# A change to a kernel

A Trainium2 kernel in raw Bass. Each change is traced through the code before it is run; then its result is given, and at the end why.

## The inputs

From the reference program:

~~~python
kernel_name = 'mk_conv_attn_hybrid_d2_conv_nchw128_r4_dfda26'
~~~

The reference program's inputs, by name, type and shape:

~~~text
x: float32 [4, 32, 16, 16]
L0_conv_in_gamma: float32 [32]
L0_conv_in_beta: float32 [32]
L0_conv_wq: float32 [32, 32]
L0_conv_bq: float32 [32]
L0_conv_wk: float32 [32, 32]
L0_conv_bk: float32 [32]
L0_conv_wv: float32 [32, 32]
L0_conv_bv: float32 [32]
L0_conv_wo: float32 [32, 32]
L0_conv_bo: float32 [32]
L0_conv_w_cbr: float32 [32, 32]
L0_conv_b_cbr: float32 [32]
L0_conv_g_cbr: float32 [32]
L0_conv_be_cbr: float32 [32]
L1_ffn_gate_w: float32 [16, 32]
L1_ffn_gate_b: float32 [16]
L1_ffn_weight1: float32 [16, 33, 128]
L1_ffn_weight2: float32 [16, 129, 32]
~~~

## The kernel

This version passes the check below.

~~~python
from contextlib import ExitStack
import numpy as np
import concourse.bass as bass
from concourse import mybir
F32 = mybir.dt.float32
ALU = mybir.AluOpType
ACT = mybir.ActivationFunctionType
AX = mybir.AxisListType
B, C, N = 4, 32, 256
P = B * C
J = N // P
E, H, K = 16, 128, 8
EP = 32
GE = P // C
NG = E // GE
EPS = 1e-5
TAKEN = -3.0e38
WARM = [14, 0, 8, 6, 2, 2, 6, 12, 4, 2, 4, 6, 0]
VEC = ["in_gamma", "in_beta", "bq", "bk", "bv", "bo", "g_cbr", "be_cbr", "gate_b"]
MAT = ["wv", "woT", "wcT"]
CON = ["ident", "center", "mean", "block", "gateT"]
def hybrid_block(nc, xv, wqk, mats, bcb, cons, masks, w1, w2, rows, out):
    with ExitStack() as ctx:
        def sb(name, shape):
            return ctx.enter_context(nc.sbuf_tensor(name, shape, F32))
        names = """x_in wqk_in wvo_in ident_in cons_in masks_in w1_in w2_in rows_in bcbr_in out_done
            eps_set hdiag_zero qm_zero
            stats agg lnv rstd xcen_ready xn_ready
            prod1_mm prod1_ready vmat0_ready prod2_mm prod2_ready bias1_mm bias1_ready xres_ready
            q_mm k_mm q_ready k_ready v_mm vu_ready vo_ready
            s_mm max_ready exp_ready pt_mm pt_dve pt_act pv_mm pv0_mm rsum_ready
            onu_ready ono_ready u_mm o_mm ustats uagg lnu urstd ucen_ready uaff y_ready
            yc_mm ysq_ready yvar_ready lny yrstd_ready xt_ready g_mm g_ready xc_mm xc_ready
            tc_mm tsq_ready tcs_ready var_mm raw_mm lnt trstd_ready logits_ready
            x2c_ready x2t_mm x2t_ready top_ready negmax_ready gexp_ready taken_ready
            wm_ready grec_ready wt_mm wt_dve wt_act pool_mm rep_ready rept_mm pool_ready h_mm h_ready
            z_mm zsel_ready zsum_ready z_ready f_mm final_dve final_act"""
        s = {n: ctx.enter_context(nc.semaphore(n)) for n in names.split()}
        ps = ctx.enter_context(nc.psum_tensor("ps", [P, 8, 512], F32))
        xvec = sb("xvec", [P, N + len(VEC)])
        xs = xvec[:, 0:N]
        qkv = sb("qkv", [P, 2, P])
        mat = sb("mat", [P, len(MAT), P])
        con = sb("con", [P, len(CON), P])
        v = {n: xvec[:, N + i:N + i + 1] for i, n in enumerate(VEC)}
        m = {n: mat[:, i, :] for i, n in enumerate(MAT)} | {"wqT": qkv[:, 0, :], "wkT": qkv[:, 1, :]}
        c = {n: con[:, i, :] for i, n in enumerate(CON)}
        msk = sb("msk", [P, E * B + GE])
        w1s = sb("w1s", [P, NG, H])
        w2s = sb("w2s", [P, E, C])
        row = sb("row", [E, 4, P])
        bcbr = sb("bcbr", [P, P])
        idle = nc.const_aps.tensor(1.0, [P, 2 * P], mybir.dt.bfloat16)
        eps = sb("eps", [P, 1])
        lnv, lnu, lny, lnt = sb("lnv", [P, 1]), sb("lnu", [P, 1]), sb("lny", [P, J, B]), sb("lnt", [P, N])
        bst, bag = sb("bst", [P, 6]), sb("bag", [P, 2])
        rstd, xcen = sb("rstd", [P, 1]), sb("xcen", [P, N])
        xn = sb("xn", [P, N])
        prod1 = sb("prod1", [P, P])
        vmat = sb("vmat", [P, 2, P])
        bias1 = sb("bias1", [P, 1])
        xres = sb("xres", [P, N])
        qm = sb("qm", [P, B, N])
        k = sb("k", [P, N])
        vt = sb("vt", [P, J, B, 2 * C])
        nmx, rsum = sb("nmx", [P, B, J]), sb("rsum", [P, J, B])
        prob = sb("prob", [P, B, J, N])
        pt = sb("pt", [P, B, J, N])
        rs = sb("rs", [P, J, B])
        on = sb("on", [P, 2, J, P])
        ubst, ubag = sb("ubst", [P, J, 6]), sb("ubag", [P, 2])
        urstd, ucen = sb("urstd", [P, 1]), sb("ucen", [P, J, P])
        uaff = sb("uaff", [P, N])
        y = sb("y", [P, N])
        ysq = sb("ysq", [P, J, B, C])
        yvar, yrstd = sb("yvar", [P, J, B]), sb("yrstd", [P, J, B])
        xt = sb("xt", [P, J, B, C])
        gbd = sb("gbd", [P, P])
        xc = sb("xc", [P, N])
        tsq, tcs = sb("tsq", [P, N]), sb("tcs", [P, N])
        trstd, logit = sb("trstd", [P, N]), sb("logit", [P, N])
        x2c = sb("x2c", [P, N])
        x2t = sb("x2t", [P, J, B, C])
        top, negmax, gsum, grec = sb("top", [P, K]), sb("negmax", [P, 1]), sb("gsum", [P, 1]), sb("grec", [P, 1])
        gexp, taken, wm = sb("gexp", [P, N]), sb("taken", [P, N]), sb("wm", [P, N])
        wt = sb("wt", [P, J, B, EP])
        rep = sb("rep", [P, GE, C])
        pooled = sb("pooled", [P, NG, GE, B])
        hdiag = sb("hdiag", [P, NG, P])
        zsel, zsum = sb("zsel", [P, GE, C]), sb("zsum", [P, C])
        zbd = sb("zbd", [P, B, C])
        fin = sb("fin", [P, N])
        def bank(i, n=512, at=0):
            return ps[:, i, at:at + n]
        def img(t, b):
            return t[b * C:(b + 1) * C, :]
        def chunk(t, j):
            return t[:, j * P:(j + 1) * P]
        Q, KK = bank(4, N), bank(5, N)
        PROD1, PROD2, BIAS1 = bank(6, 2 * P), bank(3, P), bank(2, 1)
        V = bank(7).rearrange("p (i k b c) -> p i k b c", i=J, k=2, b=B)
        O = ps[:, 0:J, 0:B * 2 * C].rearrange("p j (b c) -> p j b c", b=B)
        U, OO = ps[:, 2:2 + J, 0:P], bank(4, N)
        YC = ps[:, 4:4 + J, 0:P].rearrange("p j (b c) -> p j b c", b=B)
        G, XC, TC = bank(2, P), bank(6, N), bank(7, N)
        T = ps[:, 0:J, 0:P]
        VAR, RAW, X2T = bank(5, N), bank(4, N), bank(6, N)
        WT = ps[:, 5:5 + J, 0:P]
        POOL, REPT, Z = bank(4, C), bank(6, P), bank(7, GE * C)
        HH = [bank(2, E * B // 2), bank(5, E * B // 2)]
        block = ctx.enter_context(nc.Block())
        @block.sync
        def _(sp):
            sp.dma_start(xvec[:, :], xv).then_inc(s["x_in"], 16)
            sp.dma_start(mat[:, :, :], mats).then_inc(s["wvo_in"], 16)
            sp.dma_start(qkv[:, :, :], wqk).then_inc(s["wqk_in"], 16)
            sp.dma_start(con[:, :, :], cons).then_inc(s["cons_in"], 16)
            sp.dma_start(bcbr[:, :], bcb).then_inc(s["bcbr_in"], 16)
            sp.dma_start(row[:, :, :], rows).then_inc(s["rows_in"], 16)
            sp.dma_start(msk[:, :], masks).then_inc(s["masks_in"], 16)
            sp.dma_start(w1s[:, :, :], w1).then_inc(s["w1_in"], 16)
            sp.dma_start(w2s[:, :, :], w2).then_inc(s["w2_in"], 16)
            sp.wait_ge(s["final_dve"], 1)
            sp.dma_start(out[:, 0:P], fin[:, 0:P]).then_inc(s["out_done"], 16)
            sp.wait_ge(s["out_done"], 32)
        @block.gpsimd
        def _(pool):
            nc.gpsimd.memset(eps[:, :], EPS).then_inc(s["eps_set"], 1)
            nc.gpsimd.memset(qm[:, :, :], 0.0).then_inc(s["qm_zero"], 1)
            nc.gpsimd.memset(hdiag[:, :, :], 0.0).then_inc(s["hdiag_zero"], 1)
            pool.wait_ge(s["trstd_ready"], 1)
            pool.wait_ge(s["tcs_ready"], 1)
            nc.gpsimd.tensor_tensor(x2c[:, :], tcs[:, :], trstd[:, :], ALU.mult).then_inc(s["x2c_ready"], 1)
        @block.scalar
        def _(act):
            nc.scalar.preload_act_table_set("natural_log_exp_and_others")
            def rsqrt(dst, var, log, logged, done):
                nc.scalar.activation(log, var, ACT.Ln, bias=eps[:, :]).then_inc(logged, 1)
                act.wait_ge(logged, 1)
                nc.scalar.activation(dst, log, ACT.Exp, scale=-0.5).then_inc(done, 1)
            act.wait_ge(s["eps_set"], 1)
            act.wait_ge(s["agg"], 1)
            rsqrt(rstd[:, :], bag[:, 1:2], lnv[:, :], s["lnv"], s["rstd"])
            act.wait_ge(s["prod1_mm"], 1)
            nc.scalar.copy(prod1[:, :], PROD1[:, 0:P]).then_inc(s["prod1_ready"], 1)
            nc.scalar.copy(vmat[:, 0, :], PROD1[:, P:2 * P]).then_inc(s["vmat0_ready"], 1)
            act.wait_ge(s["k_mm"], 1)
            nc.scalar.activation(k[:, :], KK, ACT.Identity, bias=v["bk"]).then_inc(s["k_ready"], 1)
            act.wait_ge(s["prod2_mm"], 1)
            nc.scalar.copy(vmat[:, 1, :], PROD2).then_inc(s["prod2_ready"], 1)
            act.wait_ge(s["bias1_mm"], 1)
            nc.scalar.activation(bias1[:, :], BIAS1, ACT.Identity, bias=v["bo"]).then_inc(s["bias1_ready"], 1)
            act.wait_ge(s["bias1_ready"], 1)
            nc.scalar.activation(xres[:, :], xs[:, :], ACT.Identity, bias=bias1[:, :]).then_inc(s["xres_ready"], 1)
            for b in range(B):
                act.wait_ge(s["max_ready"], b + 1)
                for j in range(J):
                    nc.scalar.activation(prob[:, b, j, :], bank(b, N, j * N), ACT.Exp, bias=nmx[:, b, j:j + 1],
                                         accum_out=rsum[:, j, b:b + 1]).then_inc(s["exp_ready"], 1)
                if b == 0:
                    act.wait_ge(s["vu_ready"], 1)
                    nc.scalar.copy(vt[:, :, :, 0:C], V[:, :, 0, :, :]).then_inc(s["vo_ready"], 1)
            act.wait_ge(s["pt_mm"], B)
            nc.scalar.copy(pt[:, B - 1, :, :].rearrange("p i n -> p (i n)"), bank(4 + B - 1)).then_inc(s["pt_act"], 1)
            act.wait_ge(s["uagg"], 1)
            rsqrt(urstd[:, :], ubag[:, 1:2], lnu[:, :], s["lnu"], s["urstd"])
            for j in range(J):
                act.wait_ge(s["yc_mm"], j + 1)
                nc.scalar.activation(ysq[:, j, :, :], YC[:, j, :, :], ACT.Square, scale=float(C) ** -0.5)\
                    .then_inc(s["ysq_ready"], 1)
            act.wait_ge(s["yvar_ready"], J)
            rsqrt(yrstd[:, :, :], yvar[:, :, :], lny[:, :, :], s["lny"], s["yrstd_ready"])
            act.wait_ge(s["xc_mm"], 1)
            nc.scalar.copy(xc[:, :], XC).then_inc(s["xc_ready"], 1)
            act.wait_ge(s["tc_mm"], 1)
            nc.scalar.activation(tsq[:, :], TC, ACT.Square).then_inc(s["tsq_ready"], 1)
            act.wait_ge(s["var_mm"], 1)
            rsqrt(trstd[:, :], VAR, lnt[:, :], s["lnt"], s["trstd_ready"])
            act.wait_ge(s["negmax_ready"], 1)
            nc.scalar.activation(gexp[:, :], logit[:, :], ACT.Exp, bias=negmax[:, :],
                                 accum_out=gsum[:, :]).then_inc(s["gexp_ready"], 1)
            act.wait_ge(s["x2t_mm"], 1)
            nc.scalar.copy(x2t[:, :, :, :].rearrange("p j b c -> p (j b c)"), X2T).then_inc(s["x2t_ready"], 1)
            act.wait_ge(s["wt_mm"], 2)
            nc.scalar.copy(wt[:, 1, :, :].rearrange("p b e -> p (b e)"), WT[:, 1, :]).then_inc(s["wt_act"], 1)
            nc.scalar.preload_act_table(ACT.Gelu)
            act.wait_ge(s["hdiag_zero"], 1)
            hd = hdiag[:, :, :]
            for half in range(2):
                act.wait_ge(s["h_mm"], half + 1)
                place = bass.AP(hd.tensor, hd.offset + half * (NG // 2) * (P + GE),
                                [list(hd.ap[0]), [P + GE, NG // 2], [1, GE], [EP, B]])
                nc.scalar.activation(place, HH[half].rearrange("p (g e b) -> p g e b", e=GE, b=B),
                                     ACT.Gelu).then_inc(s["h_ready"], 1)
            act.wait_ge(s["f_mm"], 2)
            nc.scalar.copy(fin[:, P:2 * P], T[:, 1, :]).then_inc(s["final_act"], 1)
            act.wait_ge(s["final_act"], 1)
            act.dma_start(out[:, P:2 * P], fin[:, P:2 * P]).then_inc(s["out_done"], 16)
        @block.vector
        def _(dve):
            dve.wait_ge(s["x_in"], 16)
            nc.vector.bn_stats(bst[:, :], xs[:, :]).then_inc(s["stats"], 1)
            dve.wait_ge(s["stats"], 1)
            nc.vector.bn_aggr(bag[:, :], bst[:, :]).then_inc(s["agg"], 1)
            dve.wait_ge(s["agg"], 1)
            nc.vector.tensor_scalar(xcen[:, :], xs[:, :], bag[:, 0:1], v["in_gamma"],
                                    ALU.subtract, ALU.mult).then_inc(s["xcen_ready"], 1)
            dve.wait_ge(s["xcen_ready"], 1)
            dve.wait_ge(s["rstd"], 1)
            nc.vector.tensor_scalar(xn[:, :], xcen[:, :], rstd[:, :], v["in_beta"],
                                    ALU.mult, ALU.add).then_inc(s["xn_ready"], 1)
            dve.wait_ge(s["q_mm"], 1)
            dve.wait_ge(s["qm_zero"], 1)
            for b in range(B):
                nc.vector.tensor_scalar(img(qm[:, b, :], b), img(Q, b), img(v["bq"], b), float(C) ** -0.5,
                                        ALU.add, ALU.mult).then_inc(s["q_ready"], 1)
            def take_max(b):
                dve.wait_ge(s["s_mm"], b + 1)
                nc.vector.tensor_reduce(nmx[:, b, :], bank(b).rearrange("p (j m) -> p j m", j=J),
                                        AX.X, ALU.max, negate=True).then_inc(s["max_ready"], 1)
            def take_pt(b):
                dve.wait_ge(s["pt_mm"], b + 1)
                nc.vector.tensor_copy(pt[:, b, :, :].rearrange("p i n -> p (i n)"), bank(4 + b))\
                    .then_inc(s["pt_dve"], 1)
            take_max(0)
            dve.wait_ge(s["v_mm"], 1)
            dve.wait_ge(s["bcbr_in"], 16)
            nc.vector.tensor_tensor(vt[:, :, :, C:2 * C], V[:, :, 1, :, :],
                                    bcbr[:, :].rearrange("p (b c) -> p b c", b=B).unsqueeze(1)
                                    .to_broadcast([P, J, B, C]), ALU.add).then_inc(s["vu_ready"], 1)
            take_max(1)
            take_max(2)
            take_pt(0)
            take_max(3)
            take_pt(1)
            take_pt(2)
            dve.wait_ge(s["exp_ready"], J * B)
            nc.vector.reciprocal(rs[:, :, :], rsum[:, :, :]).then_inc(s["rsum_ready"], 1)
            dve.wait_ge(s["rsum_ready"], 1)
            def normalise(kind, j):
                return nc.vector.tensor_tensor(on[:, kind, j, :].rearrange("p (b c) -> p b c", b=B),
                                               O[:, j, :, kind * C:(kind + 1) * C],
                                               rs[:, j, :].unsqueeze(2).to_broadcast([P, B, C]), ALU.mult)
            dve.wait_ge(s["pv0_mm"], 1)
            normalise(1, 0).then_inc(s["onu_ready"], 1)
            dve.wait_ge(s["pv_mm"], B)
            normalise(1, 1).then_inc(s["onu_ready"], 1)
            for j in range(J):
                normalise(0, j).then_inc(s["ono_ready"], 1)
            for j in range(J):
                dve.wait_ge(s["u_mm"], j + 1)
                nc.vector.bn_stats(ubst[:, j, :], U[:, j, :]).then_inc(s["ustats"], 1)
            dve.wait_ge(s["ustats"], J)
            nc.vector.bn_aggr(ubag[:, :], ubst[:, :, :].rearrange("p j s -> p (j s)")).then_inc(s["uagg"], 1)
            dve.wait_ge(s["uagg"], 1)
            nc.vector.tensor_scalar(ucen[:, :, :], U, ubag[:, 0:1], v["g_cbr"],
                                    ALU.subtract, ALU.mult).then_inc(s["ucen_ready"], 1)
            dve.wait_ge(s["ucen_ready"], 1)
            dve.wait_ge(s["urstd"], 1)
            nc.vector.tensor_scalar(uaff[:, :], ucen[:, :, :].rearrange("p j n -> p (j n)"), urstd[:, :],
                                    v["be_cbr"], ALU.mult, ALU.add).then_inc(s["uaff"], 1)
            dve.wait_ge(s["uaff"], 1)
            dve.wait_ge(s["o_mm"], 1)
            nc.vector.scalar_tensor_tensor(y[:, :], uaff[:, :], 0.0, OO, ALU.max, ALU.add)\
                .then_inc(s["y_ready"], 1)
            for j in range(J):
                dve.wait_ge(s["ysq_ready"], j + 1)
                nc.vector.tensor_reduce(yvar[:, j, :], ysq[:, j, :, :], AX.X, ALU.add)\
                    .then_inc(s["yvar_ready"], 1)
            dve.wait_ge(s["yrstd_ready"], 1)
            nc.vector.tensor_tensor(xt[:, :, :, :], YC, yrstd[:, :, :].unsqueeze(3).to_broadcast([P, J, B, C]),
                                    ALU.mult).then_inc(s["xt_ready"], 1)
            dve.wait_ge(s["g_mm"], 1)
            dve.wait_ge(s["cons_in"], 16)
            nc.vector.tensor_tensor(gbd[:, :], G, c["block"], ALU.mult).then_inc(s["g_ready"], 1)
            dve.wait_ge(s["tsq_ready"], 1)
            nc.vector.tensor_copy(tcs[:, :], TC).then_inc(s["tcs_ready"], 1)
            dve.wait_ge(s["trstd_ready"], 1)
            dve.wait_ge(s["raw_mm"], 1)
            nc.vector.tensor_tensor(logit[:, :], RAW, trstd[:, :], ALU.mult).then_inc(s["logits_ready"], 1)
            dve.wait_ge(s["logits_ready"], 1)
            nc.vector.max(top[:, :], logit[:, :]).then_inc(s["top_ready"], 1)
            dve.wait_ge(s["top_ready"], 1)
            nc.vector.scalar_tensor_tensor(negmax[:, :], top[:, 0:1], v["gate_b"], v["gate_b"], ALU.add,
                                           ALU.subtract, reverse1=True).then_inc(s["negmax_ready"], 1)
            nc.vector.match_replace(taken[:, :], top[:, :], logit[:, :], TAKEN).then_inc(s["taken_ready"], 1)
            dve.wait_ge(s["taken_ready"], 1)
            dve.wait_ge(s["gexp_ready"], 1)
            nc.vector.scalar_tensor_tensor(wm[:, :], taken[:, :], TAKEN, gexp[:, :],
                                           ALU.is_equal, ALU.mult).then_inc(s["wm_ready"], 1)
            nc.vector.reciprocal(grec[:, :], gsum[:, :]).then_inc(s["grec_ready"], 1)
            dve.wait_ge(s["wt_mm"], 1)
            nc.vector.tensor_copy(wt[:, 0, :, :].rearrange("p b e -> p (b e)"), WT[:, 0, :])\
                .then_inc(s["wt_dve"], 1)
            dve.wait_ge(s["pool_mm"], 1)
            dve.wait_ge(s["grec_ready"], 1)
            nc.vector.tensor_scalar(rep[:, :, :], POOL.unsqueeze(1).to_broadcast([P, GE, C]), grec[:, :], None,
                                    ALU.mult).then_inc(s["rep_ready"], 1)
            dve.wait_ge(s["rept_mm"], 1)
            dve.wait_ge(s["masks_in"], 16)
            nc.vector.tensor_tensor(pooled[:, :, :, :],
                                    REPT.rearrange("p (b e) -> p b e", b=B)[:, :, 0:E]
                                    .rearrange("p b (g e) -> p g e b", g=NG),
                                    msk[:, 0:E * B].rearrange("p (g e b) -> p g e b", g=NG, e=GE),
                                    ALU.mult).then_inc(s["pool_ready"], 1)
            dve.wait_ge(s["z_mm"], 1)
            nc.vector.scalar_tensor_tensor(zsel[:, :, :], Z.rearrange("p (e c) -> p e c", e=GE), grec[:, :],
                                           msk[:, E * B:].unsqueeze(2).to_broadcast([P, GE, C]),
                                           ALU.mult, ALU.mult).then_inc(s["zsel_ready"], 1)
            dve.wait_ge(s["zsel_ready"], 1)
            nc.vector.tensor_reduce(zsum[:, :], zsel[:, :, :].rearrange("p e c -> p c e"), AX.X, ALU.add)\
                .then_inc(s["zsum_ready"], 1)
            dve.wait_ge(s["zsum_ready"], 1)
            nc.vector.tensor_tensor(zbd[:, :, :], zsum[:, :].unsqueeze(1).to_broadcast([P, B, C]),
                                    c["block"].rearrange("p (b c) -> p b c", b=B), ALU.mult)\
                .then_inc(s["z_ready"], 1)
            dve.wait_ge(s["f_mm"], 1)
            nc.vector.tensor_copy(fin[:, 0:P], T[:, 0, :]).then_inc(s["final_dve"], 1)
        @block.tensor
        def _(pe):
            mm = nc.tensor.matmul
            def keep_warm(n, at=3):
                for _ in range(n):
                    mm(bank(at, 2 * P), idle[:, 0:P], idle, start=True, stop=True)
            keep_warm(WARM[0], at=0)
            pe.wait_ge(s["wvo_in"], 16)
            pe.wait_ge(s["x_in"], 16)
            mm(PROD1[:, 0:P], m["woT"], m["wv"], start=True, stop=True)
            mm(PROD1[:, P:2 * P], m["wv"], m["woT"], start=True, stop=True).then_inc(s["prod1_mm"], 1)
            keep_warm(WARM[12], at=0)
            mm(BIAS1, m["woT"], v["bv"], start=True, stop=True).then_inc(s["bias1_mm"], 1)
            pe.wait_ge(s["xn_ready"], 1)
            pe.wait_ge(s["wqk_in"], 16)
            mm(KK, m["wkT"], xn[:, :], start=True, stop=True).then_inc(s["k_mm"], 1)
            mm(Q, m["wqT"], xn[:, :], start=True, stop=True).then_inc(s["q_mm"], 1)
            pe.wait_ge(s["prod1_ready"], 1)
            mm(PROD2, prod1[:, :], m["wcT"], start=True, stop=True).then_inc(s["prod2_mm"], 1)
            pe.wait_ge(s["vmat0_ready"], 1)
            pe.wait_ge(s["prod2_ready"], 1)
            for i in range(J):
                last = mm(V[:, i, :, :, :].rearrange("p k b c -> p (k b c)"), chunk(xn, i),
                          vmat[:, :, :].rearrange("p k c -> p (k c)"), start=True, stop=True)
            last.then_inc(s["v_mm"], 1)
            def scores(b):
                pe.wait_ge(s["q_ready"], b + 1)
                for j in range(J):
                    last = mm(bank(b, N, j * N), chunk(qm[:, b, :], j), k[:, :], start=True, stop=True)
                last.then_inc(s["s_mm"], 1)
            def transposes(b):
                pe.wait_ge(s["exp_ready"], J * (b + 1))
                for j in range(J):
                    for i in range(J):
                        last = nc.tensor.transpose(bank(4 + b, P, i * N + j * P), chunk(prob[:, b, j, :], i),
                                                   c["ident"])
                last.then_inc(s["pt_mm"], 1)
            def attend(b):
                if b < B - 1:
                    pe.wait_ge(s["pt_dve"], b + 1)
                else:
                    pe.wait_ge(s["pt_act"], 1)
                for j in range(J):
                    for i in range(J):
                        last = mm(O[:, j, b, :], chunk(pt[:, b, i, :], j), vt[:, i, b, :],
                                  start=(i == 0), stop=(i == J - 1))
                    if b == B - 1 and j == 0:
                        last.then_inc(s["pv0_mm"], 1)
                last.then_inc(s["pv_mm"], 1)
            pe.wait_ge(s["k_ready"], 1)
            scores(0)
            scores(1)
            pe.wait_ge(s["bias1_ready"], 1)
            scores(2)
            pe.wait_ge(s["cons_in"], 16)
            transposes(0)
            scores(3)
            transposes(1)
            pe.wait_ge(s["vo_ready"], 1)
            attend(0)
            transposes(2)
            attend(1)
            transposes(3)
            pe.wait_ge(s["xres_ready"], 1)
            for j in range(J):
                mm(U[:, j, :], m["wcT"], chunk(xres, j), start=True, stop=False, skip_group_check=True)
            attend(2)
            attend(3)
            for j in range(J):
                mm(chunk(OO, j), c["ident"], chunk(xres, j), start=(j == 0), stop=False, skip_group_check=True)
                pe.wait_ge(s["onu_ready"], j + 1)
                mm(U[:, j, :], on[:, 1, j, :], c["ident"], start=False, stop=True,
                   skip_group_check=True).then_inc(s["u_mm"], 1)
            for j in range(J):
                pe.wait_ge(s["ono_ready"], j + 1)
                last = mm(chunk(OO, j), on[:, 0, j, :], c["ident"], start=False, stop=True,
                          skip_group_check=True)
            last.then_inc(s["o_mm"], 1)
            keep_warm(WARM[2], at=5)
            pe.wait_ge(s["y_ready"], 1)
            for j in range(J):
                mm(YC[:, j, :, :].rearrange("p b c -> p (b c)"), chunk(y, j), c["center"],
                   start=True, stop=True).then_inc(s["yc_mm"], 1)
            mm(TC, c["center"], y[:, :], start=True, stop=False, skip_group_check=True)
            for j in range(J):
                mm(T[:, j, :], c["ident"], chunk(y, j), start=True, stop=False, skip_group_check=True)
            keep_warm(WARM[3])
            pe.wait_ge(s["xt_ready"], 1)
            xtj = [xt[:, j, :, :].rearrange("p b c -> p (b c)") for j in range(J)]
            for j in range(J):
                last = nc.tensor.transpose(chunk(XC, j), xtj[j], c["ident"])
            last.then_inc(s["xc_mm"], 1)
            for j in range(J):
                last = mm(G, xtj[j], xtj[j], start=(j == 0), stop=(j == J - 1))
            last.then_inc(s["g_mm"], 1)
            keep_warm(WARM[4])
            pe.wait_ge(s["g_ready"], 1)
            pe.wait_ge(s["xc_ready"], 1)
            mm(TC, gbd[:, :], xc[:, :], start=False, stop=True, skip_group_check=True).then_inc(s["tc_mm"], 1)
            keep_warm(WARM[5])
            pe.wait_ge(s["tsq_ready"], 1)
            mm(VAR, c["mean"], tsq[:, :], start=True, stop=True).then_inc(s["var_mm"], 1)
            pe.wait_ge(s["tcs_ready"], 1)
            mm(RAW, c["gateT"], tcs[:, :], start=True, stop=True).then_inc(s["raw_mm"], 1)
            for j in range(J):
                mm(T[:, j, :], gbd[:, :], chunk(xc, j), start=False, stop=False, skip_group_check=True)
            pe.wait_ge(s["rows_in"], 16)
            mm(HH[0], row[:, 0, :], row[:, 2, 0:E * B // 2], start=True, stop=False, skip_group_check=True)
            mm(Z, row[:, 3, :], row[:, 1, 0:C].unsqueeze(1).to_broadcast([E, GE, C]), start=True,
               stop=False, skip_group_check=True)
            keep_warm(WARM[6])
            pe.wait_ge(s["x2c_ready"], 1)
            for j in range(J):
                last = nc.tensor.transpose(chunk(X2T, j), chunk(x2c, j), c["ident"])
            last.then_inc(s["x2t_mm"], 1)
            keep_warm(WARM[7])
            pe.wait_ge(s["x2t_ready"], 1)
            pe.wait_ge(s["wm_ready"], 1)
            for j in range(J):
                nc.tensor.transpose(WT[:, j, :], chunk(wm, j), c["ident"]).then_inc(s["wt_mm"], 1)
            keep_warm(WARM[8])
            pe.wait_ge(s["wt_dve"], 1)
            pe.wait_ge(s["wt_act"], 1)
            pe.wait_ge(s["x2t_ready"], 1)
            for b in range(B):
                for j in range(J):
                    last = mm(img(POOL, b), wt[:, j, b, :], x2t[:, j, b, :], start=(j == 0), stop=(j == J - 1))
            last.then_inc(s["pool_mm"], 1)
            mm(HH[1], row[:, 0, :], row[:, 2, E * B // 2:E * B], start=True, stop=False, skip_group_check=True)
            keep_warm(WARM[9])
            pe.wait_ge(s["rep_ready"], 1)
            nc.tensor.transpose(REPT, rep[:, :, :].rearrange("p g c -> p (g c)"), c["ident"])\
                .then_inc(s["rept_mm"], 1)
            keep_warm(WARM[9])
            pe.wait_ge(s["pool_ready"], 1)
            pe.wait_ge(s["w1_in"], 16)
            for g in range(NG):
                half, at = g // (NG // 2), g % (NG // 2) * GE * B
                last = mm(HH[half][:, at:at + GE * B], w1s[:, g, :],
                          pooled[:, g, :, :].rearrange("p e b -> p (e b)"),
                          start=False, stop=True, skip_group_check=True)
                if g % (NG // 2) == NG // 2 - 1:
                    last.then_inc(s["h_mm"], 1)
            keep_warm(WARM[10])
            pe.wait_ge(s["w2_in"], 16)
            for g in range(NG):
                pe.wait_ge(s["h_ready"], g // (NG // 2) + 1)
                last = mm(Z, hdiag[:, g, :], w2s[:, g * GE:(g + 1) * GE, :].rearrange("p e c -> p (e c)"),
                          start=False, stop=(g == NG - 1), skip_group_check=True)
            last.then_inc(s["z_mm"], 1)
            keep_warm(WARM[11])
            pe.wait_ge(s["z_ready"], 1)
            for j in range(J):
                mm(T[:, j, :], zbd[:, :, :].rearrange("p b c -> p (b c)"), chunk(wm, j),
                   start=False, stop=True, skip_group_check=True).then_inc(s["f_mm"], 1)
def kernel(**inputs):
    import concourse.bacc as bacc
    from concourse.bass_utils import run_bass_kernel_spmd
    a = {n: np.asarray(t) for n, t in inputs.items()}
    f = np.float32
    def tiled(t):
        return np.tile(t, B)
    def diagonal(t):
        d = np.zeros((B, C, B, t.shape[1]), f)
        for b in range(B):
            d[b, :, b, :] = t
        return d.reshape(P, -1)
    L = "L0_conv_"
    gate_b = np.zeros(EP, f)
    gate_b[:E] = a["L1_ffn_gate_b"]
    cols = [a[L + n] for n in VEC[:-1]] + [gate_b]
    vecs = np.stack([tiled(t) for t in cols], axis=1)
    gateT = np.zeros((C, EP), f)
    gateT[:, :E] = a["L1_ffn_gate_w"].T
    xv = np.concatenate([a["x"].reshape(P, N), vecs], axis=1)
    wqk = np.stack([diagonal(a[L + "wq"].T), diagonal(a[L + "wk"].T)], axis=1)
    mats = np.stack([diagonal(t) for t in (a[L + "wv"], a[L + "wo"].T, a[L + "w_cbr"].T)], axis=1)
    blk = diagonal(np.ones((C, C), f))
    cons = np.stack([np.eye(P, dtype=f), np.eye(P, dtype=f) - blk / f(C), blk / f(C), blk,
                     diagonal(gateT)], axis=1)
    masks = np.zeros((P, E * B + GE), f)
    masks[:, :E * B] = np.broadcast_to(np.eye(GE, dtype=f)[:, None, None, :, None],
                                     (GE, C, NG, GE, B)).reshape(P, E * B)
    for b in range(B):
        masks[b * EP:b * EP + E, E * B:] = np.tile(np.eye(GE, dtype=f), (NG, 1))
    w1, w2 = a["L1_ffn_weight1"], a["L1_ffn_weight2"]
    w1g = np.ascontiguousarray(w1[:, :C, :].reshape(NG, GE, C, H).transpose(1, 2, 0, 3).reshape(P, NG, H))
    w2g = np.ascontiguousarray(w2[:, :H, :].transpose(1, 0, 2))
    rows = np.zeros((E, 4, P), f)
    rows[:, 0, :] = w1[:, C, :]
    rows[:, 1, :C] = w2[:, H, :]
    rows[:, 2, :E * B] = np.repeat(np.eye(E, dtype=f), B, axis=1)
    for b in range(B):
        rows[:, 3, b * EP:b * EP + E] = np.eye(E, dtype=f)
    arrays = {"xv": xv, "wqk": wqk, "mats": mats,
              "bcb": np.tile(a[L + "b_cbr"], (P, B)), "cons": cons,
              "masks": masks, "w1": w1g, "w2": w2g, "rows": rows}
    nc = bacc.Bacc("TRN2", target_bir_lowering=False, num_devices=1)
    args = [nc.dram_tensor(n, t.shape, F32, kind="ExternalInput").ap() for n, t in arrays.items()]
    args.append(nc.dram_tensor("out", (P, N), F32, kind="ExternalOutput").ap())
    hybrid_block(nc, *args)
    r = run_bass_kernel_spmd(nc, [arrays], core_ids=[0])
    return r.results[0]["out"].reshape(B, C, 16, 16)
~~~

## The check

Each version is built for the chip and then run in the instruction-level simulator with its race detector on. The run must end, and the outputs must be finite and agree with the reference within bounds. A version can fail by a data race, a semaphore race, a deadlock, NaN or inf, wrong values, a read of memory that it has not written, or a refusal by the build. The simulator fills memory that was never written with NaN and refuses most reads of bytes that still belong to an earlier tile.

## Change 1, to the kernel above

~~~diff
--- before.py
+++ after.py
@@ -15,7 +15,7 @@
 NG = E // GE
 EPS = 1e-5
 TAKEN = -3.0e38
-WARM = [14, 0, 8, 6, 2, 2, 6, 12, 4, 2, 4, 6, 0]
+WARM = [14, 0, 6, 4, 0, 0, 6, 12, 4, 2, 1, 6, 0]
 VEC = ["in_gamma", "in_beta", "bq", "bk", "bv", "bo", "g_cbr", "be_cbr", "gate_b"]
 MAT = ["wv", "woT", "wcT"]
 CON = ["ident", "center", "mean", "block", "gateT"]
@@ -29,10 +29,10 @@
             prod1_mm prod1_ready vmat0_ready prod2_mm prod2_ready bias1_mm bias1_ready xres_ready
             q_mm k_mm q_ready k_ready v_mm vu_ready vo_ready
             s_mm max_ready exp_ready pt_mm pt_dve pt_act pv_mm pv0_mm rsum_ready
-            onu_ready ono_ready u_mm o_mm ustats uagg lnu urstd ucen_ready uaff y_ready
+            onu_ready ono_ready u_mm o_mm ustats uagg lnu urstd ucen_ready uaff urelu y_ready
             yc_mm ysq_ready yvar_ready lny yrstd_ready xt_ready g_mm g_ready xc_mm xc_ready
             tc_mm tsq_ready tcs_ready var_mm raw_mm lnt trstd_ready logits_ready
-            x2c_ready x2t_mm x2t_ready top_ready negmax_ready gexp_ready taken_ready
+            x2c_ready x2t_mm x2t_ready top_ready negmax_ready gexp_ready gsum_ready taken_ready
             wm_ready grec_ready wt_mm wt_dve wt_act pool_mm rep_ready rept_mm pool_ready h_mm h_ready
             z_mm zsel_ready zsum_ready z_ready f_mm final_dve final_act"""
         s = {n: ctx.enter_context(nc.semaphore(n)) for n in names.split()}
@@ -51,7 +51,7 @@
         row = sb("row", [E, 4, P])
         bcbr = sb("bcbr", [P, P])
         idle = nc.const_aps.tensor(1.0, [P, 2 * P], mybir.dt.bfloat16)
-        eps = sb("eps", [P, 1])
+        eps = sb("eps", [P, P])
         lnv, lnu, lny, lnt = sb("lnv", [P, 1]), sb("lnu", [P, 1]), sb("lny", [P, J, B]), sb("lnt", [P, N])
         bst, bag = sb("bst", [P, 6]), sb("bag", [P, 2])
         rstd, xcen = sb("rstd", [P, 1]), sb("xcen", [P, N])
@@ -70,7 +70,7 @@
         on = sb("on", [P, 2, J, P])
         ubst, ubag = sb("ubst", [P, J, 6]), sb("ubag", [P, 2])
         urstd, ucen = sb("urstd", [P, 1]), sb("ucen", [P, J, P])
-        uaff = sb("uaff", [P, N])
+        uaff = sb("uaff", [P, J, P])
         y = sb("y", [P, N])
         ysq = sb("ysq", [P, J, B, C])
         yvar, yrstd = sb("yvar", [P, J, B]), sb("yrstd", [P, J, B])
@@ -82,6 +82,7 @@
         x2c = sb("x2c", [P, N])
         x2t = sb("x2t", [P, J, B, C])
         top, negmax, gsum, grec = sb("top", [P, K]), sb("negmax", [P, 1]), sb("gsum", [P, 1]), sb("grec", [P, 1])
+        gcopy = sb("gcopy", [P, N])
         gexp, taken, wm = sb("gexp", [P, N]), sb("taken", [P, N]), sb("wm", [P, N])
         wt = sb("wt", [P, J, B, EP])
         rep = sb("rep", [P, GE, C])
@@ -101,10 +102,10 @@
         V = bank(7).rearrange("p (i k b c) -> p i k b c", i=J, k=2, b=B)
         O = ps[:, 0:J, 0:B * 2 * C].rearrange("p j (b c) -> p j b c", b=B)
         U, OO = ps[:, 2:2 + J, 0:P], bank(4, N)
-        YC = ps[:, 4:4 + J, 0:P].rearrange("p j (b c) -> p j b c", b=B)
-        G, XC, TC = bank(2, P), bank(6, N), bank(7, N)
+        YC = ps[:, 5:5 + J, 0:P].rearrange("p j (b c) -> p j b c", b=B)
+        G, XC, TC = bank(2, P), bank(4, N), [bank(7, P), bank(3, P)]
         T = ps[:, 0:J, 0:P]
-        VAR, RAW, X2T = bank(5, N), bank(4, N), bank(6, N)
+        VAR, RAW, X2T = [bank(5, P), bank(2, P)], bank(4, N), bank(6, N)
         WT = ps[:, 5:5 + J, 0:P]
         POOL, REPT, Z = bank(4, C), bank(6, P), bank(7, GE * C)
         HH = [bank(2, E * B // 2), bank(5, E * B // 2)]
@@ -128,14 +129,14 @@
             nc.gpsimd.memset(eps[:, :], EPS).then_inc(s["eps_set"], 1)
             nc.gpsimd.memset(qm[:, :, :], 0.0).then_inc(s["qm_zero"], 1)
             nc.gpsimd.memset(hdiag[:, :, :], 0.0).then_inc(s["hdiag_zero"], 1)
-            pool.wait_ge(s["trstd_ready"], 1)
-            pool.wait_ge(s["tcs_ready"], 1)
+            pool.wait_ge(s["trstd_ready"], J)
+            pool.wait_ge(s["tcs_ready"], J)
             nc.gpsimd.tensor_tensor(x2c[:, :], tcs[:, :], trstd[:, :], ALU.mult).then_inc(s["x2c_ready"], 1)
         @block.scalar
         def _(act):
             nc.scalar.preload_act_table_set("natural_log_exp_and_others")
             def rsqrt(dst, var, log, logged, done):
-                nc.scalar.activation(log, var, ACT.Ln, bias=eps[:, :]).then_inc(logged, 1)
+                nc.scalar.activation(log, var, ACT.Ln, bias=eps[:, 0:1]).then_inc(logged, 1)
                 act.wait_ge(logged, 1)
                 nc.scalar.activation(dst, log, ACT.Exp, scale=-0.5).then_inc(done, 1)
             act.wait_ge(s["eps_set"], 1)
@@ -144,10 +145,10 @@
             act.wait_ge(s["prod1_mm"], 1)
             nc.scalar.copy(prod1[:, :], PROD1[:, 0:P]).then_inc(s["prod1_ready"], 1)
             nc.scalar.copy(vmat[:, 0, :], PROD1[:, P:2 * P]).then_inc(s["vmat0_ready"], 1)
+            act.wait_ge(s["prod2_mm"], 1)
+            nc.scalar.copy(vmat[:, 1, :], PROD2).then_inc(s["prod2_ready"], 1)
             act.wait_ge(s["k_mm"], 1)
             nc.scalar.activation(k[:, :], KK, ACT.Identity, bias=v["bk"]).then_inc(s["k_ready"], 1)
-            act.wait_ge(s["prod2_mm"], 1)
-            nc.scalar.copy(vmat[:, 1, :], PROD2).then_inc(s["prod2_ready"], 1)
             act.wait_ge(s["bias1_mm"], 1)
             nc.scalar.activation(bias1[:, :], BIAS1, ACT.Identity, bias=v["bo"]).then_inc(s["bias1_ready"], 1)
             act.wait_ge(s["bias1_ready"], 1)
@@ -157,30 +158,42 @@
                 for j in range(J):
                     nc.scalar.activation(prob[:, b, j, :], bank(b, N, j * N), ACT.Exp, bias=nmx[:, b, j:j + 1],
                                          accum_out=rsum[:, j, b:b + 1]).then_inc(s["exp_ready"], 1)
-                if b == 0:
+                if b == 0 and j == J - 1:
                     act.wait_ge(s["vu_ready"], 1)
                     nc.scalar.copy(vt[:, :, :, 0:C], V[:, :, 0, :, :]).then_inc(s["vo_ready"], 1)
             act.wait_ge(s["pt_mm"], B)
             nc.scalar.copy(pt[:, B - 1, :, :].rearrange("p i n -> p (i n)"), bank(4 + B - 1)).then_inc(s["pt_act"], 1)
             act.wait_ge(s["uagg"], 1)
             rsqrt(urstd[:, :], ubag[:, 1:2], lnu[:, :], s["lnu"], s["urstd"])
+            act.wait_ge(s["urstd"], 1)
+            act.wait_ge(s["ucen_ready"], 1)
+            nc.scalar.activation(uaff[:, 1, :], ucen[:, 1, :], ACT.Relu, scale=urstd[:, :],
+                                 bias=v["be_cbr"]).then_inc(s["urelu"], 1)
             for j in range(J):
                 act.wait_ge(s["yc_mm"], j + 1)
                 nc.scalar.activation(ysq[:, j, :, :], YC[:, j, :, :], ACT.Square, scale=float(C) ** -0.5)\
                     .then_inc(s["ysq_ready"], 1)
             act.wait_ge(s["yvar_ready"], J)
             rsqrt(yrstd[:, :, :], yvar[:, :, :], lny[:, :, :], s["lny"], s["yrstd_ready"])
-            act.wait_ge(s["xc_mm"], 1)
+            act.wait_ge(s["xc_mm"], J)
             nc.scalar.copy(xc[:, :], XC).then_inc(s["xc_ready"], 1)
             act.wait_ge(s["tc_mm"], 1)
-            nc.scalar.activation(tsq[:, :], TC, ACT.Square).then_inc(s["tsq_ready"], 1)
-            act.wait_ge(s["var_mm"], 1)
-            rsqrt(trstd[:, :], VAR, lnt[:, :], s["lnt"], s["trstd_ready"])
+            nc.scalar.activation(chunk(tsq, 0), TC[0], ACT.Square).then_inc(s["tsq_ready"], 1)
+            act.wait_ge(s["tc_mm"], 2)
+            nc.scalar.activation(chunk(tsq, 1), TC[1], ACT.Square).then_inc(s["tsq_ready"], 1)
+            for j in range(J):
+                act.wait_ge(s["var_mm"], j + 1)
+                nc.scalar.activation(chunk(lnt, j), VAR[j], ACT.Ln).then_inc(s["lnt"], 1)
+            for j in range(J):
+                act.wait_ge(s["lnt"], j + 1)
+                nc.scalar.activation(chunk(trstd, j), chunk(lnt, j), ACT.Exp, scale=-0.5)\
+                    .then_inc(s["trstd_ready"], 1)
             act.wait_ge(s["negmax_ready"], 1)
-            nc.scalar.activation(gexp[:, :], logit[:, :], ACT.Exp, bias=negmax[:, :],
-                                 accum_out=gsum[:, :]).then_inc(s["gexp_ready"], 1)
+            nc.scalar.activation(gexp[:, :], logit[:, :], ACT.Exp, bias=negmax[:, :]).then_inc(s["gexp_ready"], 1)
             act.wait_ge(s["x2t_mm"], 1)
             nc.scalar.copy(x2t[:, :, :, :].rearrange("p j b c -> p (j b c)"), X2T).then_inc(s["x2t_ready"], 1)
+            act.wait_ge(s["gexp_ready"], 1)
+            nc.scalar.activation(gcopy[:, :], gexp[:, :], ACT.Copy, accum_out=gsum[:, :]).then_inc(s["gsum_ready"], 1)
             act.wait_ge(s["wt_mm"], 2)
             nc.scalar.copy(wt[:, 1, :, :].rearrange("p b e -> p (b e)"), WT[:, 1, :]).then_inc(s["wt_act"], 1)
             nc.scalar.preload_act_table(ACT.Gelu)
@@ -257,28 +270,35 @@
                                     ALU.subtract, ALU.mult).then_inc(s["ucen_ready"], 1)
             dve.wait_ge(s["ucen_ready"], 1)
             dve.wait_ge(s["urstd"], 1)
-            nc.vector.tensor_scalar(uaff[:, :], ucen[:, :, :].rearrange("p j n -> p (j n)"), urstd[:, :],
+            nc.vector.tensor_scalar(uaff[:, 0, :], ucen[:, 0, :], urstd[:, :],
                                     v["be_cbr"], ALU.mult, ALU.add).then_inc(s["uaff"], 1)
             dve.wait_ge(s["uaff"], 1)
             dve.wait_ge(s["o_mm"], 1)
-            nc.vector.scalar_tensor_tensor(y[:, :], uaff[:, :], 0.0, OO, ALU.max, ALU.add)\
+            nc.vector.scalar_tensor_tensor(chunk(y, 0), uaff[:, 0, :], 0.0, chunk(OO, 0), ALU.max, ALU.add)\
                 .then_inc(s["y_ready"], 1)
+            dve.wait_ge(s["urelu"], 1)
+            nc.vector.tensor_tensor(chunk(y, 1), uaff[:, 1, :], chunk(OO, 1), ALU.add).then_inc(s["y_ready"], 1)
             for j in range(J):
                 dve.wait_ge(s["ysq_ready"], j + 1)
                 nc.vector.tensor_reduce(yvar[:, j, :], ysq[:, j, :, :], AX.X, ALU.add)\
                     .then_inc(s["yvar_ready"], 1)
             dve.wait_ge(s["yrstd_ready"], 1)
-            nc.vector.tensor_tensor(xt[:, :, :, :], YC, yrstd[:, :, :].unsqueeze(3).to_broadcast([P, J, B, C]),
-                                    ALU.mult).then_inc(s["xt_ready"], 1)
-            dve.wait_ge(s["g_mm"], 1)
+            for j in range(J):
+                nc.vector.tensor_tensor(xt[:, j, :, :], YC[:, j, :, :],
+                                        yrstd[:, j, :].unsqueeze(2).to_broadcast([P, B, C]),
+                                        ALU.mult).then_inc(s["xt_ready"], 1)
+            dve.wait_ge(s["g_mm"], J)
             dve.wait_ge(s["cons_in"], 16)
             nc.vector.tensor_tensor(gbd[:, :], G, c["block"], ALU.mult).then_inc(s["g_ready"], 1)
-            dve.wait_ge(s["tsq_ready"], 1)
-            nc.vector.tensor_copy(tcs[:, :], TC).then_inc(s["tcs_ready"], 1)
-            dve.wait_ge(s["trstd_ready"], 1)
-            dve.wait_ge(s["raw_mm"], 1)
-            nc.vector.tensor_tensor(logit[:, :], RAW, trstd[:, :], ALU.mult).then_inc(s["logits_ready"], 1)
-            dve.wait_ge(s["logits_ready"], 1)
+            for j in range(J):
+                dve.wait_ge(s["tsq_ready"], j + 1)
+                nc.vector.tensor_copy(chunk(tcs, j), TC[j]).then_inc(s["tcs_ready"], 1)
+            dve.wait_ge(s["raw_mm"], J)
+            for j in range(J):
+                dve.wait_ge(s["trstd_ready"], j + 1)
+                nc.vector.tensor_tensor(chunk(logit, j), chunk(RAW, j), chunk(trstd, j), ALU.mult)\
+                    .then_inc(s["logits_ready"], 1)
+            dve.wait_ge(s["logits_ready"], J)
             nc.vector.max(top[:, :], logit[:, :]).then_inc(s["top_ready"], 1)
             dve.wait_ge(s["top_ready"], 1)
             nc.vector.scalar_tensor_tensor(negmax[:, :], top[:, 0:1], v["gate_b"], v["gate_b"], ALU.add,
@@ -288,6 +308,7 @@
             dve.wait_ge(s["gexp_ready"], 1)
             nc.vector.scalar_tensor_tensor(wm[:, :], taken[:, :], TAKEN, gexp[:, :],
                                            ALU.is_equal, ALU.mult).then_inc(s["wm_ready"], 1)
+            dve.wait_ge(s["gsum_ready"], 1)
             nc.vector.reciprocal(grec[:, :], gsum[:, :]).then_inc(s["grec_ready"], 1)
             dve.wait_ge(s["wt_mm"], 1)
             nc.vector.tensor_copy(wt[:, 0, :, :].rearrange("p b e -> p (b e)"), WT[:, 0, :])\
@@ -327,14 +348,14 @@
             pe.wait_ge(s["x_in"], 16)
             mm(PROD1[:, 0:P], m["woT"], m["wv"], start=True, stop=True)
             mm(PROD1[:, P:2 * P], m["wv"], m["woT"], start=True, stop=True).then_inc(s["prod1_mm"], 1)
+            mm(BIAS1, m["woT"], v["bv"], start=True, stop=True).then_inc(s["bias1_mm"], 1)
             keep_warm(WARM[12], at=0)
-            mm(BIAS1, m["woT"], v["bv"], start=True, stop=True).then_inc(s["bias1_mm"], 1)
+            pe.wait_ge(s["prod1_ready"], 1)
+            mm(PROD2, prod1[:, :], m["wcT"], start=True, stop=True).then_inc(s["prod2_mm"], 1)
             pe.wait_ge(s["xn_ready"], 1)
             pe.wait_ge(s["wqk_in"], 16)
             mm(KK, m["wkT"], xn[:, :], start=True, stop=True).then_inc(s["k_mm"], 1)
             mm(Q, m["wqT"], xn[:, :], start=True, stop=True).then_inc(s["q_mm"], 1)
-            pe.wait_ge(s["prod1_ready"], 1)
-            mm(PROD2, prod1[:, :], m["wcT"], start=True, stop=True).then_inc(s["prod2_mm"], 1)
             pe.wait_ge(s["vmat0_ready"], 1)
             pe.wait_ge(s["prod2_ready"], 1)
             for i in range(J):
@@ -395,35 +416,39 @@
                           skip_group_check=True)
             last.then_inc(s["o_mm"], 1)
             keep_warm(WARM[2], at=5)
-            pe.wait_ge(s["y_ready"], 1)
-            for j in range(J):
+            for j in range(J):
+                pe.wait_ge(s["y_ready"], j + 1)
                 mm(YC[:, j, :, :].rearrange("p b c -> p (b c)"), chunk(y, j), c["center"],
                    start=True, stop=True).then_inc(s["yc_mm"], 1)
-            mm(TC, c["center"], y[:, :], start=True, stop=False, skip_group_check=True)
+            for j in range(J):
+                mm(TC[j], c["center"], chunk(y, j), start=True, stop=False, skip_group_check=True)
             for j in range(J):
                 mm(T[:, j, :], c["ident"], chunk(y, j), start=True, stop=False, skip_group_check=True)
-            keep_warm(WARM[3])
-            pe.wait_ge(s["xt_ready"], 1)
-            xtj = [xt[:, j, :, :].rearrange("p b c -> p (b c)") for j in range(J)]
-            for j in range(J):
-                last = nc.tensor.transpose(chunk(XC, j), xtj[j], c["ident"])
-            last.then_inc(s["xc_mm"], 1)
-            for j in range(J):
-                last = mm(G, xtj[j], xtj[j], start=(j == 0), stop=(j == J - 1))
-            last.then_inc(s["g_mm"], 1)
-            keep_warm(WARM[4])
+            keep_warm(WARM[3], at=2)
+            for j in range(J):
+                pe.wait_ge(s["xt_ready"], j + 1)
+                xtj = xt[:, j, :, :].rearrange("p b c -> p (b c)")
+                nc.tensor.transpose(chunk(XC, j), xtj, c["ident"]).then_inc(s["xc_mm"], 1)
+                mm(G, xtj, xtj, start=(j == 0), stop=(j == J - 1)).then_inc(s["g_mm"], 1)
+            mm(VAR[0], c["mean"], eps[:, :], start=True, stop=False, skip_group_check=True)
+            keep_warm(WARM[4], at=6)
             pe.wait_ge(s["g_ready"], 1)
             pe.wait_ge(s["xc_ready"], 1)
-            mm(TC, gbd[:, :], xc[:, :], start=False, stop=True, skip_group_check=True).then_inc(s["tc_mm"], 1)
-            keep_warm(WARM[5])
-            pe.wait_ge(s["tsq_ready"], 1)
-            mm(VAR, c["mean"], tsq[:, :], start=True, stop=True).then_inc(s["var_mm"], 1)
-            pe.wait_ge(s["tcs_ready"], 1)
-            mm(RAW, c["gateT"], tcs[:, :], start=True, stop=True).then_inc(s["raw_mm"], 1)
+            for j in range(J):
+                mm(TC[j], gbd[:, :], chunk(xc, j), start=False, stop=True, skip_group_check=True)\
+                    .then_inc(s["tc_mm"], 1)
+            mm(VAR[1], c["mean"], eps[:, :], start=True, stop=False, skip_group_check=True)
+            keep_warm(WARM[5], at=6)
+            for j in range(J):
+                pe.wait_ge(s["tsq_ready"], j + 1)
+                mm(VAR[j], c["mean"], chunk(tsq, j), start=False, stop=True, skip_group_check=True)\
+                    .then_inc(s["var_mm"], 1)
+            for j in range(J):
+                pe.wait_ge(s["tcs_ready"], j + 1)
+                mm(chunk(RAW, j), c["gateT"], chunk(tcs, j), start=True, stop=True).then_inc(s["raw_mm"], 1)
             for j in range(J):
                 mm(T[:, j, :], gbd[:, :], chunk(xc, j), start=False, stop=False, skip_group_check=True)
             pe.wait_ge(s["rows_in"], 16)
-            mm(HH[0], row[:, 0, :], row[:, 2, 0:E * B // 2], start=True, stop=False, skip_group_check=True)
             mm(Z, row[:, 3, :], row[:, 1, 0:C].unsqueeze(1).to_broadcast([E, GE, C]), start=True,
                stop=False, skip_group_check=True)
             keep_warm(WARM[6])
@@ -431,6 +456,8 @@
             for j in range(J):
                 last = nc.tensor.transpose(chunk(X2T, j), chunk(x2c, j), c["ident"])
             last.then_inc(s["x2t_mm"], 1)
+            pe.wait_ge(s["lnt"], J)
+            mm(HH[0], row[:, 0, :], row[:, 2, 0:E * B // 2], start=True, stop=False, skip_group_check=True)
             keep_warm(WARM[7])
             pe.wait_ge(s["x2t_ready"], 1)
             pe.wait_ge(s["wm_ready"], 1)
~~~

### Trace

1. Hunks in order.
- `WARM` shrinks at indices 2, 3, 4, 5 and 10 (6, 4, 0, 0, 1).
- Semaphores `urelu` and `gsum_ready` are added.
- `eps` becomes [P, P], `uaff` becomes [P, J, P], and `gcopy` [P, N] is new.
- YC moves to banks 5 and 6, and XC to bank 4. TC splits over banks 7 and 3, VAR over banks 5 and 2.
- GpSimd waits `trstd_ready` and `tcs_ready` for J = 2.
- ScalarE: bias `eps[:, 0:1]`; the PROD2 copy comes before the K activation; the condition is `b == 0 and j == J - 1`; Relu on half 1 of `uaff`; per-chunk Square, Ln and Exp; the sum moves to a Copy with `accum_out`.
- VectorE: y, xt, tcs and logit are handled per chunk; a `gsum_ready` wait is added.
- TensorE: BIAS1 stands before `keep_warm(WARM[12], at=0)` and PROD2 is issued earlier; chunked YC, TC, XC, G, VAR and RAW; eps is seeded by matmul; `HH[0]` moves behind `lnt`.

2. Opening reorder: can it deadlock? TensorE issues PROD1, then BIAS1 (bank 2), then waits `prod1_ready`. ScalarE reaches that copy after `agg` and `prod1_mm`, neither of which needs PROD2. TensorE then writes PROD2 (bank 3) and waits `xn_ready`, which needs only `rstd` from ScalarE. ScalarE waits `prod2_mm`, then `k_mm`, which is the order in which TensorE raises them. No cycle. Bank 3 is rewritten by scores(3) after `pe.wait_ge(s["prod2_ready"], 1)`, and bank 2 by scores(2) after `bias1_ready`.

3. The added `j == J - 1` stands after the j loop, where j is 1. It is always true for b = 0, so `vo_ready` still arrives.

4. Relu half. VectorE writes `ucen` and raises `ucen_ready` before it waits `urstd`. ScalarE raises `urstd`, then waits both `urstd` and `ucen_ready`, so no cycle exists. Value: relu(ucen·urstd + be_cbr), then VectorE adds OO, equal to max(uaff, 0) + OO. `scale` and `bias` are [P, 1] SBUF operands, which the Trainium skill, "ScalarE: Activation LUTs", allows; it also says relu is in every table set. `dve.wait_ge(s["urelu"], 1)` covers the read. The two halves of `uaff` are disjoint bytes.

5. Is OO in bank 4 still being read when TensorE starts YC? At `y_ready` 1, VectorE may be reading chunk 1 of OO in bank 4 while YC[0] goes to bank 5. No shared bank. Bank 5 last held pt(1), whose copy was awaited through `pt_dve`; the six warm matmuls there are TensorE's own. YC[1] goes to bank 6, where pt(2) was read before `pt_dve` 3. ScalarE reads YC[0] in bank 5 while TensorE writes bank 6.

6. TC start matmuls. Both follow `y_ready` 2. TC[0] in bank 7: pt(3) was copied before `pt_act`. TC[1] in bank 3: this was U[:, 1], read by bn_stats and by the `ucen` op. VectorE waited `ucen_ready` before producing y, so `y_ready` covers it. T starts in banks 0 and 1, whose O reads ended before `ono_ready` and `onu_ready`. Does a warm matmul land in bank 3 before TC[1] accumulates? `keep_warm(WARM[3], at=2)` uses bank 2, and `WARM[4]` and `WARM[5]` are zero with at=6. The partial sum survives.

7. xt loop. Trip j = 0: VectorE raises `xt_ready` to 1; TensorE transposes into XC[0] (bank 4) and does G start=True (bank 2) while VectorE reads YC[1] in bank 6. Bank 4 is free since `y_ready` 2. Trip j = 1: XC[1], then G start=False, stop=True. The transpose between the G halves is in another bank, so G's bits stay set. ScalarE waits `xc_mm` 2, VectorE waits `g_mm` 2.

8. VAR seeds. Is eps written before TensorE reads it? GpSimd raises `eps_set`; ScalarE waits for it, produces `rstd`, VectorE produces `xn_ready`, and TensorE waits for that. A chain of waits orders it. Value: a mean column holds 32 entries of 1/32, times EPS, giving EPS. The Ln without bias therefore sees var + EPS. VAR[0] in bank 5 is written after `xt_ready` 2, behind both YC[0] reads (ScalarE's square is behind `yrstd_ready`).

9. VAR[1] and G share bank 2, columns 0 to 127. Does the VAR[1] start wipe G before it is read? `pe.wait_ge(s["g_ready"], 1)` stands ahead of the TC matmuls, and VAR[1]'s seed follows them. VectorE's read of G is complete. Between the seeds and the start=False matmuls nothing touches bank 5 or bank 2, so both accumulate.

10. TC reads, run by values. `tc_mm` 1: ScalarE squares TC[0] (bank 7) while TensorE writes bank 3. `tc_mm` 2: ScalarE squares TC[1] (bank 3). VectorE copies TC[0] after `tsq_ready` 1, so ScalarE has left bank 7; it copies TC[1] after `tsq_ready` 2. The two engines never read one bank together. VAR[0] and VAR[1] are in separate banks, so ScalarE's Ln on bank 5 can overlap the write to bank 2.

11. RAW in bank 4 against XC: TensorE waited `xc_ready`. The second start=True clears bits of the bank only, and chunk 0 is already final. VectorE waits `raw_mm` 2 before reading either half. `keep_warm(WARM[6])` defaults to bank 3, which is TC[1]: the wait for `tcs_ready` 2 came earlier in the RAW loop, and the `tsq_ready` 2 wait before it. Both readers are done. Z in bank 7 rests on the same waits.

12. `HH[0]` starts in bank 2 after `pe.wait_ge(s["lnt"], J)`; `lnt` 2 means the Ln of VAR[1] has completed. ScalarE raises `lnt` without needing HH or X2T, so no deadlock follows. Later warm matmuls go to bank 3, leaving HH[0] intact. WT[0] in bank 5 also lies behind that `lnt` wait, X2T in bank 6 behind `xt_ready` 2 for YC[1], and WT[1] behind `x2t_ready`.

13. Chunked trstd and logit: each Exp waits `lnt` j+1 on its own engine, logit waits `trstd_ready` j+1, and max waits `logits_ready` 2. GpSimd's x2c waits 2 and 2. All inputs are whole.

14. gsum. ScalarE order: gexp, x2t copy after `x2t_mm`, then `gexp_ready`, then Copy with `accum_out`. `x2t_mm` needs only x2c. VectorE raises `wm_ready` before waiting `gsum_ready`, and TensorE's WT needs `wm_ready` and `x2t_ready`. No circle closes. The sum of the copied gexp is the former sum; the tables page describes the accumulator output as independent of the function. `gcopy` is written and never read.

15. Weighing. Each new name has a writer before its first read, and every counted wait matches two increments from one engine. New shapes such as `yrstd[:, j, :].unsqueeze(2)` give [P, B, C]. SBUF grows by under 3 KiB per partition. The riskiest new access is the VAR[1] seed over G in bank 2, closed by `pe.wait_ge(s["g_ready"], 1)`; next is the bank 3 warm-up over TC[1], closed by the `tcs_ready` waits. A small doubt stays on the builder's treatment of Copy with an accumulator. The forecast is a pass.

Verdict before the run: it passes the check (chance of passing: 90 in 100).

### Result

The version passed the check.

## Why change 1 passed

A near version failed with a data race:

~~~text
PsumBankConflict: PSUM bank conflict (core 0): PE WRITE(ps) and the earlier DVE READ(ps) both use PSUM bank 4, partitions 0-31, and nothing orders them: the earlier instruction is DVE instruction #28 and engine PE is only synchronized with DVE instructions through #27.
Prior Instruction I-212 : DVE TensorTensor wait:S[urelu]>=1 out=[dt.float32@y_set+128:[[256, 128], [1, 128]]] in=[dt.float32@uaff_set+128:[[256, 128], [1, 128]], dt.float32@ps_set+2176:[[4096, 128], [1, 128]]] op=AluOpType.add  update:S[y_ready]++1
[cut]
~~~

From that version to this one:

~~~diff
--- before.py
+++ after.py
@@ -103,6 +103,6 @@
         O = ps[:, 0:J, 0:B * 2 * C].rearrange("p j (b c) -> p j b c", b=B)
         U, OO = ps[:, 2:2 + J, 0:P], bank(4, N)
-        YC = ps[:, 4:4 + J, 0:P].rearrange("p j (b c) -> p j b c", b=B)
-        G, XC, TC = bank(2, P), bank(6, N), [bank(7, P), bank(3, P)]
+        YC = ps[:, 5:5 + J, 0:P].rearrange("p j (b c) -> p j b c", b=B)
+        G, XC, TC = bank(2, P), bank(4, N), [bank(7, P), bank(3, P)]
         T = ps[:, 0:J, 0:P]
         VAR, RAW, X2T = [bank(5, P), bank(2, P)], bank(4, N), bank(6, N)
@@ -432,5 +432,5 @@
                 mm(G, xtj, xtj, start=(j == 0), stop=(j == J - 1)).then_inc(s["g_mm"], 1)
             mm(VAR[0], c["mean"], eps[:, :], start=True, stop=False, skip_group_check=True)
-            keep_warm(WARM[4], at=4)
+            keep_warm(WARM[4], at=6)
             pe.wait_ge(s["g_ready"], 1)
             pe.wait_ge(s["xc_ready"], 1)
@@ -439,5 +439,5 @@
                     .then_inc(s["tc_mm"], 1)
             mm(VAR[1], c["mean"], eps[:, :], start=True, stop=False, skip_group_check=True)
-            keep_warm(WARM[5], at=4)
+            keep_warm(WARM[5], at=6)
             for j in range(J):
                 pe.wait_ge(s["tsq_ready"], j + 1)
~~~

The easiest place to break is the first YC matmul. TensorE now waits only `pe.wait_ge(s["y_ready"], j + 1)`. At value 1, VectorE may still be running the second addition, which reads `chunk(OO, 1)` in bank 4.

The near version had `YC = ps[:, 4:4 + J, 0:P]`, so YC[0] went into that bank. Its message names I-212, reading `ps_set+2176`, which is 4·512 + 128: OO's second half. TensorE was synchronized only through #27 while the read is #28. The printed part of the message does not show the PE instruction, but YC[0] is the only TensorE write to bank 4 between the waits for `y_ready` 1 and 2.

The passing line `YC = ps[:, 5:5 + J, 0:P]` puts YC[0] in bank 5. YC[1], in bank 6, waits for `y_ready` 2. XC moves from bank 6 to bank 4, because XC[0] is written after `xt_ready` 1 while VectorE may be reading YC[1] in bank 6. Bank 4 is free by then, since both y additions are done.

Disjoint columns do not help. The rule is in the message and in the Trainium skill, "PSUM — Partial Sum Buffer": two engines on one bank and quadrant collide whatever the addresses. Before the change, the single `y_ready` increment followed the whole read of OO, which protected bank 4.

The warm-up edits issue nothing, as `WARM[4]` and `WARM[5]` are 0.

The trace in hindsight. The forecast was right. Step 5 decided it, asking whether OO in bank 4 is still being read when YC starts and closing it with YC[0] in bank 5. Step 7 closed the matching XC question with bank 4 against YC[1] in bank 6. Step 15 ranked the VAR[1] seed over G as riskiest, while the near version's failure was the case of step 5. Its doubt about Copy with an accumulator is settled for the build and the simulator; on a chip it is not run.

To carry over. When one wait on a whole result is split into per-chunk waits, check each early write against the other engine's still-pending reads by PSUM bank and quadrant, not by columns.
